# A change to a kernel

A Trainium2 kernel in raw Bass. Each change is traced through the code before it is run; then its result is given, and at the end why.

## The inputs

From the reference program:

~~~python
kernel_name = 'mk_cond_resid_d2_seqx_r2_135c8f'
~~~

The reference program's inputs, by name, type and shape:

~~~text
x: float32 [64, 128, 2048]
itok_B_0_15: int32 [64]
itok_B_78_3631: int32 [64]
L0_cond_weights: float32 [16, 128, 128]
L1_cond_log_dt: float32 [128]
L1_cond_C: float32 [128, 64, 2]
L1_cond_log_A_real: float32 [128, 64]
L1_cond_A_imag: float32 [128, 64]
L1_cond_D: float32 [128]
~~~

## The kernel

This version passes the check below. Parts that the changes do not touch are left out, as marked.

~~~python
import math
from contextlib import ExitStack
import concourse.bass as bass
from concourse import mybir
F32 = mybir.dt.float32
F16 = mybir.dt.float16
I32 = mybir.dt.int32
U8 = mybir.dt.uint8
ALU = mybir.AluOpType
ACT = mybir.ActivationFunctionType
P = 128
NB, H, T = 64, 128, 2048
NC = 16
NM = 64
Q = 256
NJ = T // Q
JJ = 2
NG = NJ // JJ
ROWS = JJ * NB
HT = H // 2
NS = 9
US = 8.0
KS = 256.0
ROUND = 1.5 * 2.0 ** 23
TWO_PI_HI = 6.28125
TWO_PI_LO = 2 * math.pi - TWO_PI_HI
LN2_HI = 0.693359375
LN2_LO = math.log(2.0) - LN2_HI
KROW = 3 * P
MUL, ADD, SUB = ALU.mult, ALU.add, ALU.subtract
TAPS = 30
PIECES = 5
WAVES = 4
XS = 6
STAGES = 4
PAIRS = H // 2
UN = 4
PEELED = 3
LOOPS = (PAIRS - 4 - PEELED + 1) // UN
def ap(t, offset, dims, parts=P, first=0):
    width = 1
    for n in t.shape[1:]:
        width *= n
    return bass.AP(t, offset + first * width, [[width, parts]] + [list(d) for d in dims])
def build(nc, x, cond, length, w_in, log_dt, c_in, log_a, a_im, d_in, out):
    u_dram = nc.dram_tensor("u_scratch", [H, ROWS, NG, Q], F32, kind="Internal")
    k_dram = nc.dram_tensor("k_scratch", [H, 2, KROW], F16, kind="Internal")
    ctx = ExitStack()
    with ctx:
        def sb(name, shape, dt, where=ctx):
            return where.enter_context(nc.sbuf_tensor(name, shape, dt))
        def sem(name):
            return ctx.enter_context(nc.semaphore(name))
        cond_sb = sb("cond_sb", [1, NB], I32)
# ... lines 55 to 58 left out
        pad = sb("pad", [P, 8], F32)
        d_col = sb("d_col", [P, 1], F32)
        ident = sb("ident", [P, P], F32)
        sign = sb("sign", [P, P], F16)
        eyes = sb("eyes", [P, 2, NM], F16)
        lam_v = sb("lam_v", [P, H, 2, 2], F16)
        mask_i = sb("mask_i", [P, Q], I32)
        mask = sb("mask", [P, NG, Q], U8)
        a_re, a_imt = (sb(f"alpha_{n}", [P, H, 16], F32) for n in ("re", "im"))
        b_re, b_imt = (sb(f"beta_{n}", [P, H, 16], F32) for n in ("re", "im"))
        mixing = ExitStack()
        w_f = sb("w_f", [P, NC, H], F32, mixing)
        x_f = [sb(f"x_f{i}", [P, T], F32, mixing) for i in range(XS)]
        stage = [sb(f"stage{i}", [P, JJ, NG, Q], F32, mixing) for i in range(STAGES)]
        w_buf = [sb(f"w_buf{i}", [P, H], F32, mixing) for i in range(XS)]
# ... lines 74 to 76 left out
        u_t = [sb(f"u_t{i}", [P, 2, 2, 2, NG * ROWS], F16, rows) for i in range(4)]
# ... lines 78 to 95 left out
        st_sb = [sb(f"st_sb{i}", [P, 2, 2, NG * ROWS], F16, tables) for i in range(2)]
        g_x = [sb(f"g_x{i}", [P, 2, Q], F32, tables) for i in range(2)]
        g_y = [sb(f"g_y{i}", [P, 2, Q], F32, tables) for i in range(2)]
        g_sb = [sb(f"g_sb{i}", [P, 2, 2, Q], F16, tables) for i in range(4)]
        gt_sb = [sb(f"gt_sb{i}", [P, 2, 2, 2, P], F16, tables) for i in range(2)]
# ... lines 101 to 110 left out
        s_re, s_im, k_a, k_b, c_top = (sb(n, [P, H], F32) for n in ("s_re", "s_im", "k_a", "k_b", "c_top"))
        k_zero = sb("k_zero", [P, 1], F32)
        k_head = sb("k_head", [P, 2, P], F16)
        k_body = [sb(f"k_body{k}", [16, 2, HT, 16], F16) for k in range(2)]
        bank = ctx.enter_context(nc.psum_tensor("bank", [P, 8, 512], F32))
        s_in = [sem(f"s_in{i}") for i in range(5)]
        s_const, s_tr, s_dve, s_pool = (sem(n) for n in ("s_const", "s_tr", "s_dve", "s_pool"))
        s_turn, s_wave, s_abs, s_wi = (sem(n) for n in ("s_turn", "s_wave", "s_abs", "s_wi"))
        s_tab, s_msk, s_zero = (sem(n) for n in ("s_tab", "s_msk", "s_zero"))
        s_km, s_kh, s_kl, s_kd = (sem(n) for n in ("s_km", "s_kh", "s_kl", "s_kd"))
        s_x = [sem(f"s_x{i}") for i in range(XS)]
        s_w = [sem(f"s_w{i}") for i in range(XS)]
        s_mm, s_ev = sem("s_mm"), sem("s_ev")
        s_us = [sem(f"s_us{i}") for i in range(STAGES)]
        s_row = [sem(f"s_row{i}") for i in range(4)]
        s_store = [sem(f"s_store{i}") for i in range(4)]
        s_t = [sem(f"s_t{i}") for i in range(4)]
        s_ut, s_uh, s_ul = (sem(n) for n in ("s_ut", "s_uh", "s_ul"))
        s_gx, s_gs, s_gh, s_g, s_lam, s_gt, s_gte = (
            sem(n) for n in ("s_gx", "s_gs", "s_gh", "s_g", "s_lam", "s_gt", "s_gte"))
        s_st, s_sth, s_stl = (sem(n) for n in ("s_st", "s_sth", "s_stl"))
        s_out, s_y, s_ov = (sem(n) for n in ("s_out", "s_y", "s_ov"))
        block = ctx.enter_context(nc.Block())
        class Chain:
            def __init__(self, eng, s):
                self.eng, self.s, self.n = eng, s, 0
            def __call__(self, ins):
                ins.then_inc(self.s, 1)
                self.n += 1
                self.eng.wait_ge(self.s, self.n)
        def slots(eng, body):
            for c in range(PEELED):
                body(0, c)
            with eng.Fori(0, LOOPS) as i:
                for c in range(PEELED, PEELED + UN):
                    body(i, c)
            for c in range(UN * LOOPS + PEELED, PAIRS + 2):
                body(0, c)
        def has(i, c):
            return not isinstance(i, int) or 0 <= c < PAIRS
        def wait(eng, s, value):
            if not isinstance(value, int) or value > 0:
                eng.wait_ge(s, value)
        def state(t, part, j):
            return ap(t, part * NG * ROWS + j * NB, [[2 * NG * ROWS, 2], [1, NB]])
        def new_state(j):
            return bank[:, 0:2, (j - 1) * NB:j * NB]
        @block.sync
        def _(sp):
            sp.dma_start(nat[0][:, 0:NM], log_a[:, :]).then_inc(s_in[0], 16)
            sp.dma_start(nat[0][:, NM:P], log_a[:, :]).then_inc(s_in[0], 16)
            sp.dma_start(nat[1][:, 0:NM], a_im[:, :]).then_inc(s_in[0], 16)
            sp.dma_start(nat[1][:, NM:P], a_im[:, :]).then_inc(s_in[0], 16)
            sp.dma_start(nat[2][:, 0:P], c_in.rearrange("h n c -> h (n c)")).then_inc(s_in[0], 16)
            sp.dma_start(nat[2][:, P:2 * P], c_in.rearrange("h n c -> h (n c)")).then_inc(s_in[0], 16)
            sp.dma_start(cond_sb[:, :], cond.rearrange("(a b) -> a b", a=1)).then_inc(s_in[3], 16)
            sp.dma_start(logs[:, 0, :], log_dt.partition_broadcast(P)).then_inc(s_in[1], 16)
            def load_x(n):
                wait(sp, s_mm, n - XS + 1)
                sp.dma_start(x_f[n % XS][:, :], x[n, :, :]).then_inc(s_x[n % XS], 16)
            def store_u(n):
                sp.wait_ge(s_ev, 2 * (n + 1))
                dst = bass.AP(u_dram, n * NG * Q, [[ROWS * NG * Q, H], [NB * NG * Q, JJ], [1, NG * Q]])
                sp.dma_start(dst, stage[n % STAGES][:, :, :, :].rearrange("p j a t -> p j (a t)"))\
                    .then_inc(s_us[n % STAGES], 16)
            for n in range(XS):
                load_x(n)
            for j in range(JJ):
                sp.dma_start(len_i[j * NB:(j + 1) * NB, :], length.rearrange("(b a) -> b a", a=1),
                             allow_slow_non_contiguous=True).then_inc(s_in[4], 16)
            sp.dma_start(d_col[:, :], d_in.rearrange("(h a) -> h a", a=1)).then_inc(s_in[4], 16)
            for n in range(NB):
                if 1 <= n <= NB - XS:
                    load_x(n + XS - 1)
                store_u(n)
            def load_u(i, c):
                wait(sp, s_ov, 4 * (UN * i + c - 3))
                sp.dma_start(u_row[c % 4][:, :, :, :].rearrange("p h g q -> p h (g q)"),
                             u_dram.ap()[bass.ds(2 * (UN * i + c), 2), :, :, :].rearrange("h p g q -> p h (g q)"))\
                    .then_inc(s_row[c % 4], 16)
            def load_toeplitz(i, c):
                wait(sp, s_out, 4 * (UN * i + c - 3))
                src = bass.AP(k_dram, (UN * i + c) * (4 * KROW), [[1, P], [KROW, 4], [1, Q]])
                sp.dma_start(toep[c % 4][:, :, :, :].rearrange("p h a t -> p (h a) t"), src)\
                    .then_inc(s_t[c % 4], 16)
            def store_out(i, c, h):
                o = 2 * (c % 2) + h
                sp.wait_ge(s_ov, 4 * (UN * i + c) + 2 * h + 2)
                for j in range(JJ):
                    dst = bass.AP(out.tensor, (2 * (UN * i + c) + h) * T + j * Q,
                                  [[H * T, NB], [JJ * Q, NG], [1, Q]])
                    sp.dma_start(dst, o_sb[o][j * NB:(j + 1) * NB, :, :]).then_inc(s_store[o], 16)
            sp.wait_ge(s_kd, 80)
            for r in range(STAGES):
                sp.wait_ge(s_us[r], 16 * len(range(r, NB, STAGES)))
            for c in range(2):
                load_u(0, c)
                load_toeplitz(0, c)
            def slot(i, c):
                if has(i, c + 2):
                    load_toeplitz(i, c + 2)
                if has(i, c - 2):
                    store_out(i, c - 2, 1)
                if has(i, c + 2):
                    load_u(i, c + 2)
                if has(i, c - 1):
                    store_out(i, c - 1, 0)
            slots(sp, slot)
            for o in range(4):
                sp.wait_ge(s_store[o], 32 * (PAIRS // 2))
        @block.gpsimd
        def _(pool):
            do = Chain(pool, s_const)
            do(pool.memset(ident[:, :], 0.0))
            do(pool.affine_select(out=ident[:, :], in_=ident[:, :], compare_op=ALU.not_equal, fill=1.0,
                                  base=0, pattern=[[-1, P]], channel_multiplier=1))
            for n in range(NS):
                do(pool.memset(p2[:, n:n + 1], 2.0 ** n))
            do(pool.memset(quarter_turn[:, :], math.pi / 2))
            do(pool.memset(sign[:, :], 0.0))
            do(pool.memset(eyes[:, :, :], 0.0))
            for lo, fill in ((0, 1.0), (NM, -1.0)):
                part = sign[lo:lo + NM, lo:lo + NM]
                do(pool.affine_select(out=part, in_=part, compare_op=ALU.not_equal, fill=fill,
                                      base=0, pattern=[[-1, NM]], channel_multiplier=1))
                for half in range(2):
                    part = eyes[lo:lo + NM, half, :]
                    do(pool.affine_select(out=part, in_=part, compare_op=ALU.not_equal, fill=1.0,
                                          base=0, pattern=[[-1, NM]], channel_multiplier=1))
            do(pool.iota(mask_i[:, :], pattern=[[1, Q]], base=0, channel_multiplier=0))
            do(pool.iota(row_i[:, :], pattern=[[0, 1]], base=0, channel_multiplier=Q // NB))
            pool.sem_inc(s_msk, 1)
            def outer(i, c):
                r, n = c % 2, UN * i + c
                wait(pool, s_g, n - 1)
                for dst, ta, tb in ((g_x, a_re, b_re), (g_y, a_imt, b_imt)):
                    for h in range(2):
                        o = (2 * n + h) * 16
                        pool.tensor_tensor(out=ap(dst[r], h * Q, [[16, 16], [1, 16]]),
                                           in0=ap(ta, o, [[1, 16], [0, 16]]),
                                           in1=ap(tb, o, [[0, 16], [1, 16]]), op=MUL).then_inc(s_gx, 1)
                pool.wait_ge(s_gx, 4 * n + 4)
                pool.tensor_tensor(out=g_x[r][:, :, :], in0=g_x[r][:, :, :], in1=g_y[r][:, :, :], op=SUB)\
                    .then_inc(s_gs, 1)
            def outer_lo(i, c):
                pool.wait_ge(s_gh, UN * i + c + 1)
                pool.tensor_tensor(out=g_sb[c % 4][:, :, 1, :], in0=g_x[c % 2][:, :, :],
                                   in1=g_sb[c % 4][:, :, 0, :], op=SUB).then_inc(s_g, 1)
            def make_lambda(i, c):
                n = UN * i + c
                wait(pool, s_st, 7 * (n - 1))
                pool.tensor_tensor(out=lam_sb[c % 2][:, :, :, :, :].rearrange("p h a k m -> p (h a) k m"),
                                   in0=ap(eyes, 0, [[0, 4], [NM, 2], [1, NM]]),
                                   in1=ap(lam_v, 8 * n, [[2, 4], [1, 2], [0, NM]]), op=MUL).then_inc(s_lam, 1)
            pool.wait_ge(s_tab, 1)
            do2 = Chain(pool, s_pool)
            for t in st_sb:
                do2(pool.memset(t[:, :, :, 0:NB], 0.0))
            pool.sem_inc(s_zero, 1)
            outer(0, 0)
            outer(0, 1)
            make_lambda(0, 0)
            for k in range(2):
                pool.wait_ge(s_kl, 2 * k + 2)
                for part in range(2):
                    dst = bass.AP(k_dram, (2 * HT * k + part) * KROW + P, [[16, 16], [2 * KROW, HT], [1, 16]])
                    pool.dma_start(dst, k_body[k][:, part, :, :]).then_inc(s_kd, 16)
            pool.wait_ge(s_kl, PIECES)
            pool.dma_start(k_dram.ap()[:, :, 0:P], k_head[:, :, :]).then_inc(s_kd, 16)
            outer_lo(0, 0)
            outer_lo(0, 1)
            def slot(i, c):
                if has(i, c + 2):
                    outer(i, c + 2)
                if has(i, c + 1):
                    make_lambda(i, c + 1)
                if has(i, c + 2):
                    outer_lo(i, c + 2)
            slots(pool, slot)
        @block.tensor
        def _(pe):
            pe.wait_ge(s_const, 2)
            pe.wait_ge(s_in[0], 96)
            srcs = [nat[0][:, 0:P], nat[1][:, 0:P],
                    ap(nat[2], 0, [[P, 2], [2, NM]]), ap(nat[2], 1, [[P, 2], [2, NM]])]
            for k, src in enumerate(srcs):
                last = pe.transpose(bank[:, 4 + k, 0:P], src, ident[:, :])
            last.then_inc(s_tr, 1)
            def taps(piece, b):
                if piece == 0:
                    pe.wait_ge(s_tab, 1)
                if piece < PIECES - 1:
                    for h in range(32):
                        last = pe.matmul(bank[0:16, b, h * 16:(h + 1) * 16], k_lhs[:, 32 * piece + h, :],
                                         b_re[:, 32 * piece + h, :], start=True, stop=True)
                else:
                    last = pe.matmul(bank[:, b, 0:1], c_top[:, :], b_re[:, 0, 0:1], start=True, stop=True)
                last.then_inc(s_km, 1)
            for n in range(NB):
                if n == 1:
                    pe.wait_ge(s_dve, 4)
                wait(pe, s_ev, 2 * (n - 1))
                piece = n - TAPS
                if 0 <= piece < PIECES:
                    taps(piece, 4 * (n % 2))
                pe.wait_ge(s_x[n % XS], 16 * (n // XS + 1))
                pe.wait_ge(s_w[n % XS], 16 * (n // XS + 1))
                for k in (1, 2, 3, 0):
                    if k == 0 and 0 <= piece < PIECES:
                        pe.wait_ge(s_kl, piece + 1)
                    last = pe.matmul(bank[:, 4 * (n % 2) + k, :], w_buf[n % XS][:, :],
                                     x_f[n % XS][:, k * 512:(k + 1) * 512], start=True, stop=True)
                last.then_inc(s_mm, 1)
            def transpose_g(i, c):
                n = UN * i + c
                pe.wait_ge(s_g, n + 1)
                wait(pe, s_gte, 2 * n)
                for h in range(2):
                    for tb in range(2):
                        for part in range(2):
                            last = pe.matmul(bank[:, 6 + h, (2 * tb + part) * P:(2 * tb + part + 1) * P],
                                             g_sb[c % 4][:, h, part, (1 - tb) * P:(2 - tb) * P], sign[:, :],
                                             start=True, stop=True)
                    last.then_inc(s_gt, 1)
            def transpose_u(i, c, k):
                q, g, n = k // NG, k % NG, UN * i + c
                if k == 0:
                    pe.wait_ge(s_row[c % 4], 16 * (i + c // 4 + 1))
                if g == 0:
                    wait(pe, s_ul, 4 * n + q - 1)
                h, tb = q // 2, q % 2
                last = pe.transpose(bank[:, 4 + q % 2, g * P:(g + 1) * P],
                                    u_row[c % 4][:, h, g, tb * P:(tb + 1) * P], ident[:, :])
                if g == NG - 1:
                    last.then_inc(s_ut, 1)
            SPLIT = ((0, 0), (1, 0), (0, 1))
            def inputs_to_state(i, c):
                n = UN * i + c
                pe.wait_ge(s_gte, 2 * n + 2)
                pe.wait_ge(s_ul, 4 * n + 4)
                wait(pe, s_stl, 7 * n)
                for h in range(2):
                    for m, (tb, (a, b)) in enumerate((tb, ab) for tb in range(2) for ab in SPLIT):
                        last = pe.matmul(bank[:, h, 0:(NJ - 1) * NB], gt_sb[c % 2][:, h, tb, a, :],
                                         u_t[c % 4][:, h, tb, b, 0:(NJ - 1) * NB],
                                         start=(m == 0), stop=(m == 5))
                last.then_inc(s_st, 1)
            def advance(i, c, j):
                n = UN * i + c
                pe.wait_ge(s_lam, n + 1)
                pe.wait_ge(s_sth, 7 * n + j)
                pe.wait_ge(s_stl, 7 * n + j)
                for h in range(2):
                    for m, (a, b) in enumerate(SPLIT):
                        last = pe.matmul(bank[:, h, j * NB:(j + 1) * NB],
                                         lam_sb[c % 2][:, h, a, :, :].rearrange("p k m -> p (k m)"),
                                         st_sb[c % 2][:, h, b, j * NB:(j + 1) * NB], start=False, stop=(m == 2),
                                         skip_group_check=True)
                last.then_inc(s_st, 1)
            def out_part(i, c, k, between):
                h, gr, n = k // NG, k % NG, UN * i + c
                u, g, t, st = u_t[c % 4], g_sb[c % 4], toep[c % 4], st_sb[c % 2]
                y, col = 2 + (k // 2) % 2, (gr % 2) * Q
                if k == 0:
                    pe.wait_ge(s_t[c % 4], 16 * (i + c // 4 + 1))
                if k % 2 == 0:
                    wait(pe, s_y, 4 * n + k // 2 - 1)
                if h == 0:
                    pe.wait_ge(s_sth, 7 * n + JJ * gr + 1)
                    pe.wait_ge(s_stl, 7 * n + JJ * gr + 1)
                first = True
                for tb in range(2):
                    for a in range(2):
                        lhs = u[:, h, tb, a, gr * ROWS:(gr + 1) * ROWS]
                        for b in range(2 - a):
                            pe.matmul(bank[:, y, col + tb * P:col + Q], lhs, t[:, h, b, 0:Q - tb * P],
                                      start=first, stop=False, skip_group_check=True)
                            if first:
                                between(2 * k)
                            first = False
                for m, (a, b) in enumerate(SPLIT):
                    last = pe.matmul(bank[:, y, col:col + Q], st[:, h, a, gr * ROWS:(gr + 1) * ROWS],
                                     g[:, h, b, :], start=False, stop=(m == 2), skip_group_check=True)
                    if m == 0:
                        between(2 * k + 1)
                if k % 2 == 1:
                    last.then_inc(s_out, 1)
            pe.wait_ge(s_ev, 2 * NB)
            transpose_g(0, 0)
            for k in range(16):
                transpose_u(0, 0, k)
            pe.wait_ge(s_zero, 1)
            def slot(i, c):
                now, before, after = has(i, c), has(i, c - 1), has(i, c + 1)
                def between(k):
                    if after:
                        transpose_u(i, c + 1, k)
                for k in range(8):
                    if k == 2 and now:
                        inputs_to_state(i, c)
                    if k == 5 and after:
                        transpose_g(i, c + 1)
                    if before:
                        out_part(i, c - 1, k, between)
                    else:
                        between(2 * k)
                        between(2 * k + 1)
                    if now and k >= 2:
                        advance(i, c, k - 1)
            slots(pe, slot)
        @block.scalar
        def _(act):
            act.dma_start(w_f[:, :, :], w_in.rearrange("s c d -> c s d")).then_inc(s_in[2], 16)
            def waves_of_turns():
                act.wait_ge(s_turn, 1)
                act.activation(waves[:, 0:NS, :], turns, ACT.Sin, scale=6.283185)
                act.activation(waves[:, 2 * NS, :], waves[:, NS, :], ACT.Sin, scale=3.1415925).then_inc(s_abs, 1)
                act.wait_ge(s_abs, 1)
                act.activation(turns, turns, ACT.Abs).then_inc(s_abs, 1)
                act.wait_ge(s_abs, 2)
                act.activation(turns, turns, ACT.Sin, scale=-6.283185, bias=quarter_turn[:, 0:1])\
                    .then_inc(s_wave, 1)
            def taps_hi(piece, b):
                act.wait_ge(s_km, piece + 1)
                half = slice(32 * (piece % 2), 32 * (piece % 2) + 32)
                act.activation(k_body[piece // 2][:, 0, half, :].rearrange("p h a -> p (h a)"),
                               bank[0:16, b, :], ACT.Copy).then_inc(s_kh, 1)
            def g_hi(i, c):
                n = UN * i + c
                act.wait_ge(s_gs, n + 1)
                wait(act, s_out, 4 * (n - 4))
                act.activation(g_sb[c % 4][:, :, 0, :], g_x[c % 2][:, :, :], ACT.Copy).then_inc(s_gh, 1)
            def load_w(n):
                sel = act.value_load(cond_sb[0:1, n:n + 1], min_val=0, max_val=NC - 1)
                wait(act, s_mm, n - XS + 1)
                act.dma_start(w_buf[n % XS][:, :], ap(w_f, sel * H, [[1, H]])).then_inc(s_w[n % XS], 16)
            act.wait_ge(s_in[3], 16)
            act.wait_ge(s_wi, 1)
            for n in range(XS):
                load_w(n)
            act.wait_ge(s_const, 12)
            for n in range(NB):
                if TAPS <= n < TAPS + PIECES - 1:
                    taps_hi(n - TAPS, 4 * (n % 2))
                act.wait_ge(s_mm, n + 1)
                wait(act, s_us[n % STAGES], 16 * (n // STAGES))
                mixed = bank[:, 4 * (n % 2):4 * (n % 2) + 4, :].rearrange("p a (j b t) -> p j a b t", b=2, t=P)
                for j in range(JJ):
                    act.activation(stage[n % STAGES][:, j, :, :].rearrange("p a (b t) -> p a b t", t=P),
                                   mixed[:, j, :, :, ::-1], ACT.Copy).then_inc(s_ev, 1)
                if n + XS < NB:
                    load_w(n + XS)
                if n == WAVES:
                    waves_of_turns()
                if n == TAPS + PIECES:
                    g_hi(0, 0)
                    g_hi(0, 1)
            def u_hi(i, c, q):
                n = UN * i + c
                act.wait_ge(s_ut, 4 * n + q + 1)
                if q == 0:
                    wait(act, s_out, 4 * (n - 3))
                act.activation(u_t[c % 4][:, q // 2, q % 2, 0, :], bank[:, 4 + q % 2, :], ACT.Copy, scale=US)\
                    .then_inc(s_uh, 1)
            def evac_gt(i, c):
                n = UN * i + c
                for h in range(2):
                    act.wait_ge(s_gt, 2 * n + h + 1)
                    wait(act, s_st, 7 * (n - 1) - 6)
                    act.activation(gt_sb[c % 2][:, h, :, :, :].rearrange("p a b m -> p (a b m)"),
                                   bank[:, 6 + h, :], ACT.Copy).then_inc(s_gte, 1)
            def state_hi(i, c, j):
                n = UN * i + c
                act.wait_ge(s_st, 7 * n + j)
                if j == 1:
                    wait(act, s_out, 4 * (n - 1))
                act.activation(state(st_sb[c % 2], 0, j), new_state(j), ACT.Copy).then_inc(s_sth, 1)
            def out_evac(i, c, v):
                n = UN * i + c
                o = 2 * (c % 2) + v // 2
                act.wait_ge(s_out, 4 * n + v + 1)
                if v % 2 == 0 and (c >= 2 or not isinstance(i, int)):
                    act.wait_ge(s_store[o], 32 * (UN // 2 * i + c // 2))
                act.activation(o_sb[o][:, 2 * (v % 2):2 * (v % 2) + 2, :].rearrange("p g t -> p (g t)"),
                               bank[:, 2 + v % 2, :], ACT.Copy, scale=1.0 / (US * KS)).then_inc(s_y, 1)
            evac_gt(0, 0)
            for q in range(3):
                u_hi(0, 0, q)
            def slot(i, c):
                for what, of, k in (("s", c - 1, 7), ("u", c, 3), ("o", c - 2, 3), ("g", c + 2, 0), ("u", c + 1, 0),
                                    ("o", c - 1, 0), ("s", c, 1), ("s", c, 2), ("u", c + 1, 1), ("s", c, 3),
                                    ("o", c - 1, 1), ("s", c, 4), ("t", c + 1, 0), ("s", c, 5), ("u", c + 1, 2),
                                    ("s", c, 6), ("o", c - 1, 2)):
                    if has(i, of):
                        if what == "s":
                            state_hi(i, of, k)
                        elif what == "u":
                            u_hi(i, of, k)
                        elif what == "o":
                            out_evac(i, of, k)
                        elif what == "g":
                            g_hi(i, of)
                        else:
                            evac_gt(i, of)
            slots(act, slot)
        @block.vector
        def _(dve):
            do = Chain(dve, s_dve)
            def ts(o, a, s1, s2, op0, op1=None):
                do(dve.tensor_scalar(o, a, s1, s2, op0, op1) if op1 else dve.tensor_scalar(o, a, s1, None, op0))
            def tt(o, a, b, op):
                do(dve.tensor_tensor(out=o, in0=a, in1=b, op=op))
            def stt(o, a, s, b, op0, op1):
                do(dve.scalar_tensor_tensor(out=o, in0=a, scalar=s, in1=b, op0=op0, op1=op1))
            def exponential(o, v, k, r, p, ki):
                ts(r, v, 88.0, -87.0, ALU.min, ALU.max)
                ts(k, r, 1 / math.log(2.0), ROUND, MUL, ADD)
                ts(k, k, ROUND, None, SUB)
                stt(r, k, -LN2_HI, r, MUL, ADD)
                stt(r, k, -LN2_LO, r, MUL, ADD)
                ts(p, r, 1 / 5040, None, MUL)
                for d in (720, 120, 24, 6, 2, 1):
                    stt(p, p, 1 / d, r, ADD, MUL)
                ts(ki, k, 127.0, 2.0 ** 23, ADD, MUL)
                stt(o, p, 1.0, ki.bitcast(F32), ADD, MUL)
            def rsqrt(y, d, t):
                ts(y.bitcast(I32), d.bitcast(I32), -0.5, float(0x5F3759DF), MUL, ADD)
                for _ in range(3):
                    tt(t, y, y, MUL)
                    tt(t, t, d, MUL)
                    ts(t, t, -0.5, 1.5, MUL, ADD)
                    tt(y, y, t, MUL)
            dve.wait_ge(s_in[2], 16)
            dve.wait_ge(s_const, 2)
            dve.tensor_tensor(out=w_f[:, :, :], in0=w_f[:, :, :], in1=ap(ident, 0, [[0, NC], [1, P]]), op=ADD)\
                .then_inc(s_wi, 1)
            dve.wait_ge(s_tr, 1)
            do(dve.tensor_copy(logs[:, 1, :], bank[:, 4, 0:P]))
            for k, t in enumerate((ai, cr, ci)):
                do(dve.tensor_copy(t[:, :], bank[:, 5 + k, 0:P]))
            dve.wait_ge(s_in[1], 16)
            exponential(exps[:, :, :], logs[:, :, :], *(t[:, :, :] for t in ex), ex_i[:, :, :])
            dt, om, cy, f = exps[:, 0, :], omega[:, :], cycles[:, :], freq[:, :]
# ... lines 554 to 560 left out
            ts(f, om, 1 / (2 * math.pi), None, MUL)
            dve.wait_ge(s_const, 12)
            tt(turns, ap(freq, 0, [[0, NS], [1, H]]), ap(p2, 0, [[1, NS], [0, H]]), MUL)
            ts(turns_r[:, :, :], turns, ROUND, ROUND, ADD, SUB)
# ... lines 565 to 578 left out
            stt(amp, p, 1.0, ki, ADD, MUL)
            dve.wait_ge(s_wave, 1)
            tt(pw_im[:, :, :], amp, waves[:, 0:NS, :], MUL)
            tt(pw_re[:, :, :], amp, waves[:, NS:2 * NS, :], MUL)
# ... lines 583 to 593 left out
            def complex_mul(o_re, o_im, x_re, x_im, y_re, y_im):
                tt(t1, x_re, y_re, MUL)
                tt(t2, x_im, y_im, MUL)
                tt(o_re, t1, t2, SUB)
                tt(t1, x_re, y_im, MUL)
                tt(t2, x_im, y_re, MUL)
                tt(o_im, t1, t2, ADD)
# ... lines 601 to 632 left out
            stt(t2, t2, 0.5, yy, MUL, MUL)
            tt(kk, t1, t2, SUB)
            tt(kk, kk, t3, MUL)
            tt(s_re[:, :], t2, kk, ADD)
            tt(t1, t1, kk, SUB)
            tt(s_im[:, :], t1, qr, MUL)
            do(dve.tensor_copy(k_a[0:NM, :], s_re[0:NM, :]))
            do(dve.tensor_copy(k_a[NM:P, :], s_im[NM:P, :]))
            ts(k_b[0:NM, :], s_im[0:NM, :], -1.0, None, MUL)
            do(dve.tensor_copy(k_b[NM:P, :], s_re[NM:P, :]))
            for lo, sg in ((0, 1.0), (NM, -1.0)):
                part = slice(lo, lo + NM)
                for t, s in ((a_re, s_re), (a_imt, s_im)):
                    ts(t[part, :, 0:1].rearrange("p h a -> p (h a)"), s[part, :], sg, None, MUL)
            do(dve.memset(b_re[0:NM, :, 0:1], 1.0))
            do(dve.memset(b_imt[0:NM, :, 0:1], 0.0))
            do(dve.memset(b_re[NM:P, :, 0:1], 0.0))
            do(dve.memset(b_imt[NM:P, :, 0:1], -1.0))
            def product(dst, p1, f1, p2_, f2, op, z0, z, hn):
                for h0 in range(0, H, hn):
                    def v(t, o):
                        return ap(t, h0 * 16 + o, [[16, hn], [1, z]])
                    def fac(t, o):
                        return ap(t, o + h0, [[1, hn], [0, z]])
                    tmp = ap(tmp_t, 0, [[z, hn], [1, z]])
                    tt(v(dst, z0), v(p1, 0), fac(*f1), MUL)
                    tt(tmp, v(p2_, 0), fac(*f2), MUL)
                    tt(v(dst, z0), v(dst, z0), tmp, op)
# ... lines 661 to 673 left out
            dve.sem_inc(s_tab, 1)
            dve.wait_ge(s_in[4], 16 * (JJ + 1))
            do(dve.tensor_copy(len_f[:, NG:NG + 1], len_i[:, :]))
            ts(d_col[:, :], d_col[:, :], KS, KS, MUL, ADD)
# ... lines 678 to 684 left out
            for piece in range(PIECES - 1):
                dve.wait_ge(s_kh, piece + 1)
                half = slice(32 * (piece % 2), 32 * (piece % 2) + 32)
                dve.tensor_tensor(out=k_body[piece // 2][:, 1, half, :].rearrange("p h a -> p (h a)"),
                                  in0=bank[0:16, 4 * ((TAPS + piece) % 2), :],
                                  in1=k_body[piece // 2][:, 0, half, :].rearrange("p h a -> p (h a)"), op=SUB)\
                    .then_inc(s_kl, 1)
            do(dve.memset(k_head[:, :, :], 0.0))
            dve.wait_ge(s_km, PIECES)
            tt(k_zero[:, 0:1], bank[:, 4 * ((TAPS + PIECES - 1) % 2), 0:1], d_col[:, :], ADD)
            do(dve.tensor_copy(k_head[:, 0, P - 1:P], k_zero[:, 0:1]))
            tt(k_head[:, 1, P - 1:P], k_zero[:, 0:1], k_head[:, 0, P - 1:P], SUB)
            dve.sem_inc(s_kl, 1)
            def u_lo(i, c, q):
                dve.wait_ge(s_uh, 4 * (UN * i + c) + q + 1)
                t = u_t[c % 4]
                dve.scalar_tensor_tensor(out=t[:, q // 2, q % 2, 1, :], in0=bank[:, 4 + q % 2, :], scalar=US,
                                         in1=t[:, q // 2, q % 2, 0, :], op0=MUL, op1=SUB).then_inc(s_ul, 1)
            def state_lo(i, c, j):
                dve.wait_ge(s_sth, 7 * (UN * i + c) + j)
                dve.tensor_tensor(out=state(st_sb[c % 2], 1, j), in0=new_state(j),
                                  in1=state(st_sb[c % 2], 0, j), op=SUB).then_inc(s_stl, 1)
            def overlay(i, c, v):
                dve.wait_ge(s_y, 4 * (UN * i + c) + v + 1)
                at = 4 * (c % 2) + v
                dve.memset(pad[0:1, at:at + 1], 0.0)
                g2 = slice(2 * (v % 2), 2 * (v % 2) + 2)
                dve.copy_predicated(o_sb[2 * (c % 2) + v // 2][:, g2, :].rearrange("p g (b t) -> p (g b) t", t=P),
                                    mask[:, g2, :].rearrange("p g (b t) -> p (g b) t", t=P),
                                    u_row[c % 4][:, v // 2, g2, :].rearrange("p g (b t) -> p (g b) t", t=P)[:, :, ::-1])\
                    .then_inc(s_ov, 1)
            for q in range(3):
                u_lo(0, 0, q)
            def slot(i, c):
                for what, of, k in (("s", c - 1, 7), ("u", c, 3), ("o", c - 2, 3), ("u", c + 1, 0), ("o", c - 1, 0),
                                    ("s", c, 1), ("s", c, 2), ("s", c, 3), ("u", c + 1, 1), ("s", c, 4),
                                    ("o", c - 1, 1), ("s", c, 5), ("u", c + 1, 2), ("s", c, 6), ("o", c - 1, 2)):
                    if has(i, of):
                        if what == "s":
                            state_lo(i, of, k)
                        elif what == "u":
                            u_lo(i, of, k)
                        else:
                            overlay(i, of, k)
            slots(dve, slot)
_INS = ["x", "itok_B_0_15", "itok_B_78_3631", "L0_cond_weights", "L1_cond_log_dt", "L1_cond_C",
        "L1_cond_log_A_real", "L1_cond_A_imag", "L1_cond_D"]
def kernel(**inputs):
# ... lines 733 to 738 left out
    for name in _INS:
        a = _np.ascontiguousarray(inputs[name])
        arrays[f"in_{name}"] = a
        args.append(nc.dram_tensor(f"in_{name}", a.shape, _mybir.dt.from_np(a.dtype), kind="ExternalInput").ap())
    shape = arrays["in_x"].shape
    args.append(nc.dram_tensor("out_0", shape, _mybir.dt.float32, kind="ExternalOutput").ap())
# ... lines 745 to 748 left out
~~~

## The check

Each version is built for the chip and then run in the instruction-level simulator with its race detector on. The run must end, and the outputs must be finite and agree with the reference within bounds. A version can fail by a data race, a semaphore race, a deadlock, NaN or inf, wrong values, a read of memory that it has not written, or a refusal by the build. The simulator fills memory that was never written with NaN and refuses most reads of bytes that still belong to an earlier tile. The race detector takes semaphore waits and drains, with what follows from them, as order. Queue order serves between TensorE's matmuls and transposes, except in the row-tile case below; on another engine it does not order a compute instruction's write after an earlier compute instruction's read, whatever the distance. It also counts as data races, when nothing orders them, two engines on one PSUM bank and 32-partition quadrant, reads included; two matmuls from different row tiles of one tiling mode into one bank and quadrant; and two Pool instructions in which different Q7 cores both read or both write the same 16 partitions, the cores being counted from each operand's start partition. A wait on an engine's compute instruction covers its earlier compute instructions. Most reads of SBUF or PSUM bytes last written under another tensor's name are refused, padding included.

## Change 1, to the kernel above

~~~diff
--- before.py
+++ after.py
@@ -59,7 +59,6 @@
         pad = sb("pad", [P, 8], F32)
         d_col = sb("d_col", [P, 1], F32)
         ident = sb("ident", [P, P], F32)
-        sign = sb("sign", [P, P], F16)
         eyes = sb("eyes", [P, 2, NM], F16)
         lam_v = sb("lam_v", [P, H, 2, 2], F16)
         mask_i = sb("mask_i", [P, Q], I32)
@@ -115,19 +114,19 @@
         bank = ctx.enter_context(nc.psum_tensor("bank", [P, 8, 512], F32))
         s_in = [sem(f"s_in{i}") for i in range(5)]
         s_const, s_tr, s_dve, s_pool = (sem(n) for n in ("s_const", "s_tr", "s_dve", "s_pool"))
-        s_turn, s_wave, s_abs, s_wi = (sem(n) for n in ("s_turn", "s_wave", "s_abs", "s_wi"))
+        s_turn, s_wave, s_abs = (sem(n) for n in ("s_turn", "s_wave", "s_abs"))
         s_tab, s_msk, s_zero = (sem(n) for n in ("s_tab", "s_msk", "s_zero"))
         s_km, s_kh, s_kl, s_kd = (sem(n) for n in ("s_km", "s_kh", "s_kl", "s_kd"))
         s_x = [sem(f"s_x{i}") for i in range(XS)]
-        s_w = [sem(f"s_w{i}") for i in range(XS)]
+        s_w = sem("s_w")
         s_mm, s_ev = sem("s_mm"), sem("s_ev")
         s_us = [sem(f"s_us{i}") for i in range(STAGES)]
         s_row = [sem(f"s_row{i}") for i in range(4)]
         s_store = [sem(f"s_store{i}") for i in range(4)]
         s_t = [sem(f"s_t{i}") for i in range(4)]
         s_ut, s_uh, s_ul = (sem(n) for n in ("s_ut", "s_uh", "s_ul"))
-        s_gx, s_gs, s_gh, s_g, s_lam, s_gt, s_gte = (
-            sem(n) for n in ("s_gx", "s_gs", "s_gh", "s_g", "s_lam", "s_gt", "s_gte"))
+        s_gx, s_gs, s_gh, s_g, s_go, s_lam, s_gt = (
+            sem(n) for n in ("s_gx", "s_gs", "s_gh", "s_g", "s_go", "s_lam", "s_gt"))
         s_st, s_sth, s_stl = (sem(n) for n in ("s_st", "s_sth", "s_stl"))
         s_out, s_y, s_ov = (sem(n) for n in ("s_out", "s_y", "s_ov"))
         block = ctx.enter_context(nc.Block())
@@ -193,6 +192,11 @@
                 src = bass.AP(k_dram, (UN * i + c) * (4 * KROW), [[1, P], [KROW, 4], [1, Q]])
                 sp.dma_start(toep[c % 4][:, :, :, :].rearrange("p h a t -> p (h a) t"), src)\
                     .then_inc(s_t[c % 4], 16)
+            def transpose_g(i, c):
+                for lo in (0, NM):
+                    sp.dma_start(gt_sb[c % 2][:, :, :, :, lo:lo + NM].rearrange("p h a b m -> p (h a b) m"),
+                                 g_sb[c % 4][NM - lo:P - lo, :, :, :].rearrange("p h a t -> p (h a t)"),
+                                 transpose=True).then_inc(s_gt, 16)
             def store_out(i, c, h):
                 o = 2 * (c % 2) + h
                 sp.wait_ge(s_ov, 4 * (UN * i + c) + 2 * h + 2)
@@ -200,6 +204,8 @@
                     dst = bass.AP(out.tensor, (2 * (UN * i + c) + h) * T + j * Q,
                                   [[H * T, NB], [JJ * Q, NG], [1, Q]])
                     sp.dma_start(dst, o_sb[o][j * NB:(j + 1) * NB, :, :]).then_inc(s_store[o], 16)
+            sp.wait_ge(s_g, 1)
+            transpose_g(0, 0)
             sp.wait_ge(s_kd, 80)
             for r in range(STAGES):
                 sp.wait_ge(s_us[r], 16 * len(range(r, NB, STAGES)))
@@ -208,11 +214,17 @@
                 load_toeplitz(0, c)
             def slot(i, c):
                 if has(i, c + 2):
-                    load_toeplitz(i, c + 2)
+                    load_u(i, c + 2)
                 if has(i, c - 2):
                     store_out(i, c - 2, 1)
+                if has(i, c + 1):
+                    wait(sp, s_st, 7 * (UN * i + c) - 6)
+                    sp.sem_inc(s_go, 1)
+                    sp.wait_ge(s_g, UN * i + c + 2)
+                    sp.sem_inc(s_go, 1)
+                    transpose_g(i, c + 1)
                 if has(i, c + 2):
-                    load_u(i, c + 2)
+                    load_toeplitz(i, c + 2)
                 if has(i, c - 1):
                     store_out(i, c - 1, 0)
             slots(sp, slot)
@@ -227,12 +239,8 @@
             for n in range(NS):
                 do(pool.memset(p2[:, n:n + 1], 2.0 ** n))
             do(pool.memset(quarter_turn[:, :], math.pi / 2))
-            do(pool.memset(sign[:, :], 0.0))
             do(pool.memset(eyes[:, :, :], 0.0))
-            for lo, fill in ((0, 1.0), (NM, -1.0)):
-                part = sign[lo:lo + NM, lo:lo + NM]
-                do(pool.affine_select(out=part, in_=part, compare_op=ALU.not_equal, fill=fill,
-                                      base=0, pattern=[[-1, NM]], channel_multiplier=1))
+            for lo in (0, NM):
                 for half in range(2):
                     part = eyes[lo:lo + NM, half, :]
                     do(pool.affine_select(out=part, in_=part, compare_op=ALU.not_equal, fill=1.0,
@@ -262,23 +270,34 @@
                 pool.tensor_tensor(out=lam_sb[c % 2][:, :, :, :, :].rearrange("p h a k m -> p (h a) k m"),
                                    in0=ap(eyes, 0, [[0, 4], [NM, 2], [1, NM]]),
                                    in1=ap(lam_v, 8 * n, [[2, 4], [1, 2], [0, NM]]), op=MUL).then_inc(s_lam, 1)
-            pool.wait_ge(s_tab, 1)
+            def weights(n):
+                sel = pool.value_load(cond_sb[0:1, n:n + 1], min_val=0, max_val=NC - 1)
+                wait(pool, s_mm, n - XS + 1)
+                pool.tensor_tensor(out=w_buf[n % XS][:, :], in0=ap(w_f, sel * H, [[1, H]]), in1=ident[:, :], op=ADD)\
+                    .then_inc(s_w, 1)
             do2 = Chain(pool, s_pool)
-            for t in st_sb:
-                do2(pool.memset(t[:, :, :, 0:NB], 0.0))
-            pool.sem_inc(s_zero, 1)
-            outer(0, 0)
-            outer(0, 1)
-            make_lambda(0, 0)
-            for k in range(2):
-                pool.wait_ge(s_kl, 2 * k + 2)
-                for part in range(2):
-                    dst = bass.AP(k_dram, (2 * HT * k + part) * KROW + P, [[16, 16], [2 * KROW, HT], [1, 16]])
-                    pool.dma_start(dst, k_body[k][:, part, :, :]).then_inc(s_kd, 16)
-            pool.wait_ge(s_kl, PIECES)
-            pool.dma_start(k_dram.ap()[:, :, 0:P], k_head[:, :, :]).then_inc(s_kd, 16)
-            outer_lo(0, 0)
-            outer_lo(0, 1)
+            pool.wait_ge(s_in[2], 16)
+            pool.wait_ge(s_in[3], 16)
+            for n in range(NB):
+                weights(n)
+                if n == TAPS:
+                    pool.wait_ge(s_tab, 1)
+                    for t in st_sb:
+                        do2(pool.memset(t[:, :, :, 0:NB], 0.0))
+                    pool.sem_inc(s_zero, 1)
+                    outer(0, 0)
+                    outer(0, 1)
+                    make_lambda(0, 0)
+                if n == TAPS + PIECES + XS:
+                    outer_lo(0, 0)
+                    outer_lo(0, 1)
+                    for k in range(2):
+                        pool.wait_ge(s_kl, 2 * k + 2)
+                        for part in range(2):
+                            dst = bass.AP(k_dram, (2 * HT * k + part) * KROW + P, [[16, 16], [2 * KROW, HT], [1, 16]])
+                            pool.dma_start(dst, k_body[k][:, part, :, :]).then_inc(s_kd, 16)
+                    pool.wait_ge(s_kl, PIECES)
+                    pool.dma_start(k_dram.ap()[:, :, 0:P], k_head[:, :, :]).then_inc(s_kd, 16)
             def slot(i, c):
                 if has(i, c + 2):
                     outer(i, c + 2)
@@ -314,44 +333,33 @@
                 if 0 <= piece < PIECES:
                     taps(piece, 4 * (n % 2))
                 pe.wait_ge(s_x[n % XS], 16 * (n // XS + 1))
-                pe.wait_ge(s_w[n % XS], 16 * (n // XS + 1))
+                pe.wait_ge(s_w, n + 1)
                 for k in (1, 2, 3, 0):
                     if k == 0 and 0 <= piece < PIECES:
                         pe.wait_ge(s_kl, piece + 1)
                     last = pe.matmul(bank[:, 4 * (n % 2) + k, :], w_buf[n % XS][:, :],
                                      x_f[n % XS][:, k * 512:(k + 1) * 512], start=True, stop=True)
                 last.then_inc(s_mm, 1)
-            def transpose_g(i, c):
-                n = UN * i + c
-                pe.wait_ge(s_g, n + 1)
-                wait(pe, s_gte, 2 * n)
-                for h in range(2):
-                    for tb in range(2):
-                        for part in range(2):
-                            last = pe.matmul(bank[:, 6 + h, (2 * tb + part) * P:(2 * tb + part + 1) * P],
-                                             g_sb[c % 4][:, h, part, (1 - tb) * P:(2 - tb) * P], sign[:, :],
-                                             start=True, stop=True)
-                    last.then_inc(s_gt, 1)
             def transpose_u(i, c, k):
                 q, g, n = k // NG, k % NG, UN * i + c
                 if k == 0:
                     pe.wait_ge(s_row[c % 4], 16 * (i + c // 4 + 1))
                 if g == 0:
-                    wait(pe, s_ul, 4 * n + q - 1)
+                    wait(pe, s_ul, 4 * n + q - 3)
                 h, tb = q // 2, q % 2
-                last = pe.transpose(bank[:, 4 + q % 2, g * P:(g + 1) * P],
+                last = pe.transpose(bank[:, 4 + q, g * P:(g + 1) * P],
                                     u_row[c % 4][:, h, g, tb * P:(tb + 1) * P], ident[:, :])
                 if g == NG - 1:
                     last.then_inc(s_ut, 1)
             SPLIT = ((0, 0), (1, 0), (0, 1))
             def inputs_to_state(i, c):
                 n = UN * i + c
-                pe.wait_ge(s_gte, 2 * n + 2)
+                pe.wait_ge(s_gt, 32 * (n + 1))
                 pe.wait_ge(s_ul, 4 * n + 4)
                 wait(pe, s_stl, 7 * n)
                 for h in range(2):
                     for m, (tb, (a, b)) in enumerate((tb, ab) for tb in range(2) for ab in SPLIT):
-                        last = pe.matmul(bank[:, h, 0:(NJ - 1) * NB], gt_sb[c % 2][:, h, tb, a, :],
+                        last = pe.matmul(bank[:, h, 0:(NJ - 1) * NB], gt_sb[c % 2][:, h, a, 1 - tb, :],
                                          u_t[c % 4][:, h, tb, b, 0:(NJ - 1) * NB],
                                          start=(m == 0), stop=(m == 5))
                 last.then_inc(s_st, 1)
@@ -396,7 +404,6 @@
                 if k % 2 == 1:
                     last.then_inc(s_out, 1)
             pe.wait_ge(s_ev, 2 * NB)
-            transpose_g(0, 0)
             for k in range(16):
                 transpose_u(0, 0, k)
             pe.wait_ge(s_zero, 1)
@@ -408,8 +415,6 @@
                 for k in range(8):
                     if k == 2 and now:
                         inputs_to_state(i, c)
-                    if k == 5 and after:
-                        transpose_g(i, c + 1)
                     if before:
                         out_part(i, c - 1, k, between)
                     else:
@@ -440,14 +445,6 @@
                 act.wait_ge(s_gs, n + 1)
                 wait(act, s_out, 4 * (n - 4))
                 act.activation(g_sb[c % 4][:, :, 0, :], g_x[c % 2][:, :, :], ACT.Copy).then_inc(s_gh, 1)
-            def load_w(n):
-                sel = act.value_load(cond_sb[0:1, n:n + 1], min_val=0, max_val=NC - 1)
-                wait(act, s_mm, n - XS + 1)
-                act.dma_start(w_buf[n % XS][:, :], ap(w_f, sel * H, [[1, H]])).then_inc(s_w[n % XS], 16)
-            act.wait_ge(s_in[3], 16)
-            act.wait_ge(s_wi, 1)
-            for n in range(XS):
-                load_w(n)
             act.wait_ge(s_const, 12)
             for n in range(NB):
                 if TAPS <= n < TAPS + PIECES - 1:
@@ -458,8 +455,6 @@
                 for j in range(JJ):
                     act.activation(stage[n % STAGES][:, j, :, :].rearrange("p a (b t) -> p a b t", t=P),
                                    mixed[:, j, :, :, ::-1], ACT.Copy).then_inc(s_ev, 1)
-                if n + XS < NB:
-                    load_w(n + XS)
                 if n == WAVES:
                     waves_of_turns()
                 if n == TAPS + PIECES:
@@ -470,15 +465,8 @@
                 act.wait_ge(s_ut, 4 * n + q + 1)
                 if q == 0:
                     wait(act, s_out, 4 * (n - 3))
-                act.activation(u_t[c % 4][:, q // 2, q % 2, 0, :], bank[:, 4 + q % 2, :], ACT.Copy, scale=US)\
+                act.activation(u_t[c % 4][:, q // 2, q % 2, 0, :], bank[:, 4 + q, :], ACT.Copy, scale=US)\
                     .then_inc(s_uh, 1)
-            def evac_gt(i, c):
-                n = UN * i + c
-                for h in range(2):
-                    act.wait_ge(s_gt, 2 * n + h + 1)
-                    wait(act, s_st, 7 * (n - 1) - 6)
-                    act.activation(gt_sb[c % 2][:, h, :, :, :].rearrange("p a b m -> p (a b m)"),
-                                   bank[:, 6 + h, :], ACT.Copy).then_inc(s_gte, 1)
             def state_hi(i, c, j):
                 n = UN * i + c
                 act.wait_ge(s_st, 7 * n + j)
@@ -493,13 +481,12 @@
                     act.wait_ge(s_store[o], 32 * (UN // 2 * i + c // 2))
                 act.activation(o_sb[o][:, 2 * (v % 2):2 * (v % 2) + 2, :].rearrange("p g t -> p (g t)"),
                                bank[:, 2 + v % 2, :], ACT.Copy, scale=1.0 / (US * KS)).then_inc(s_y, 1)
-            evac_gt(0, 0)
             for q in range(3):
                 u_hi(0, 0, q)
             def slot(i, c):
                 for what, of, k in (("s", c - 1, 7), ("u", c, 3), ("o", c - 2, 3), ("g", c + 2, 0), ("u", c + 1, 0),
                                     ("o", c - 1, 0), ("s", c, 1), ("s", c, 2), ("u", c + 1, 1), ("s", c, 3),
-                                    ("o", c - 1, 1), ("s", c, 4), ("t", c + 1, 0), ("s", c, 5), ("u", c + 1, 2),
+                                    ("o", c - 1, 1), ("s", c, 4), ("s", c, 5), ("u", c + 1, 2),
                                     ("s", c, 6), ("o", c - 1, 2)):
                     if has(i, of):
                         if what == "s":
@@ -508,10 +495,8 @@
                             u_hi(i, of, k)
                         elif what == "o":
                             out_evac(i, of, k)
-                        elif what == "g":
+                        else:
                             g_hi(i, of)
-                        else:
-                            evac_gt(i, of)
             slots(act, slot)
         @block.vector
         def _(dve):
@@ -540,10 +525,6 @@
                     tt(t, t, d, MUL)
                     ts(t, t, -0.5, 1.5, MUL, ADD)
                     tt(y, y, t, MUL)
-            dve.wait_ge(s_in[2], 16)
-            dve.wait_ge(s_const, 2)
-            dve.tensor_tensor(out=w_f[:, :, :], in0=w_f[:, :, :], in1=ap(ident, 0, [[0, NC], [1, P]]), op=ADD)\
-                .then_inc(s_wi, 1)
             dve.wait_ge(s_tr, 1)
             do(dve.tensor_copy(logs[:, 1, :], bank[:, 4, 0:P]))
             for k, t in enumerate((ai, cr, ci)):
@@ -636,13 +617,17 @@
             tt(s_re[:, :], t2, kk, ADD)
             tt(t1, t1, kk, SUB)
             tt(s_im[:, :], t1, qr, MUL)
-            do(dve.tensor_copy(k_a[0:NM, :], s_re[0:NM, :]))
-            do(dve.tensor_copy(k_a[NM:P, :], s_im[NM:P, :]))
-            ts(k_b[0:NM, :], s_im[0:NM, :], -1.0, None, MUL)
-            do(dve.tensor_copy(k_b[NM:P, :], s_re[NM:P, :]))
+            tt(t2, s_re[:, :], s_im[:, :], ADD)
+            ts(t2, t2, math.sqrt(0.5), None, MUL)
+            tt(t3, s_im[:, :], s_re[:, :], SUB)
+            ts(t3, t3, math.sqrt(0.5), None, MUL)
+            ts(k_a[0:NM, :], t3[0:NM, :], -1.0, None, MUL)
+            do(dve.tensor_copy(k_a[NM:P, :], t2[NM:P, :]))
+            ts(k_b[0:NM, :], t2[0:NM, :], -1.0, None, MUL)
+            ts(k_b[NM:P, :], t3[NM:P, :], -1.0, None, MUL)
             for lo, sg in ((0, 1.0), (NM, -1.0)):
                 part = slice(lo, lo + NM)
-                for t, s in ((a_re, s_re), (a_imt, s_im)):
+                for t, s in ((a_re, t2), (a_imt, t3)):
                     ts(t[part, :, 0:1].rearrange("p h a -> p (h a)"), s[part, :], sg, None, MUL)
             do(dve.memset(b_re[0:NM, :, 0:1], 1.0))
             do(dve.memset(b_imt[0:NM, :, 0:1], 0.0))
@@ -698,7 +683,7 @@
             def u_lo(i, c, q):
                 dve.wait_ge(s_uh, 4 * (UN * i + c) + q + 1)
                 t = u_t[c % 4]
-                dve.scalar_tensor_tensor(out=t[:, q // 2, q % 2, 1, :], in0=bank[:, 4 + q % 2, :], scalar=US,
+                dve.scalar_tensor_tensor(out=t[:, q // 2, q % 2, 1, :], in0=bank[:, 4 + q, :], scalar=US,
                                          in1=t[:, q // 2, q % 2, 0, :], op0=MUL, op1=SUB).then_inc(s_ul, 1)
             def state_lo(i, c, j):
                 dve.wait_ge(s_sth, 7 * (UN * i + c) + j)
~~~

### Trace

1. Hunks in order.
- `sign` goes. `s_wi`, `s_gte` and the `s_w[]` list go; a single `s_w` and `s_go` come.
- SP gains `transpose_g`: two DMA transposes `g_sb[c%4]` -> `gt_sb[c%2]`, each +16 on `s_gt`. `load_u` and `load_toeplitz` swap places.
- Pool drops the `sign` fills, builds `w_buf` itself (`weights`), and runs its setup work at n==30 and n==41.
- PE waits on `s_w`, loses `transpose_g`, uses banks 4+q, waits `s_gt` >= 32(n+1), indexes `gt_sb[.., h, a, 1-tb, :]`.
- Act loses `load_w` and `evac_gt`; `u_hi` reads bank 4+q.
- DVE loses the `w_f` add. `k_a`, `k_b`, `a_re`, `a_imt` come from `t2`, `t3`. `u_lo` reads bank 4+q.

2. Does `weights` read and write safely? It reads `w_f` (waits `s_in[2]` 16, the Act DMA), `cond_sb` (`s_in[3]` 16) and `ident` (Pool, each write waited by `Chain`). All operands are SBUF fp32, legal for Pool. Trip n=0: `s_mm` -5, no wait. n=6 rewrites `w_buf[0]` after `s_mm` >= 1; n=63 after `s_mm` >= 58. PE reads after `s_w` >= n+1, and `s_w` is raised only by Pool's instructions in turn. All start at partition 0, so each core owns the same rows throughout. This closes.

3. Can Pool's new order stall? At n=30 it waits `s_tab`. DVE gets there through `s_wave`, which Act gives at n=4; PE reached n=30 on weights already issued. At n=41 `s_mm` >= 36 holds first, so pieces 0..4 have passed their `s_kl` waits. `outer_lo(0, 0)` needs `s_gh` 1, from Act at n=35, whose `s_gs` 2 was supplied by the outers at n=30. No cycle. `s_const` 12 still counts 2+9+1 instructions, all before the removed fills.

4. Banks 4+q: `wait(pe, s_ul, 4 * n + q - 3)` equals 4(n-1)+q+1, exactly `u_lo(n-1, q)`, the last reader of that bank, and it follows `u_hi(n-1, q)`. For n=0 there is no wait, but `s_ev` 128 and the `s_kl` waits cover the mixing reads. The old users of banks 6 and 7 are gone. Closed.

5. Does the algebra hold? Before, `g` = [Re w; -Im w] and `sign` gave [Re w; Im w]. Now s' = s(1-i)/sqrt2, with real part `t2` and imaginary part `t3`. The swapped transpose gives [-Im w'; Re w'] = i w'. Output times input is i w'w' = ww, since i·e^(-i pi/2)=1. The taps factor must become i s': real -t3, imaginary t2. `k_a` = [-t3; t2] and `k_b` = [-t2; -t3] match the old pattern [re; im], [-im; re]. The lines that form `k_lhs` and `c_top`, and that define `t2` and `t3`, are left out, so only the pattern can be confirmed.

6. Layout: the source is 64 partitions by 1024 (h a t), the destination [128, 8, 64]. Column (h a b) of block b holds t = 128b+p, and `1 - tb` selects the block that the old `(1 - tb) * P` did. The dtype is 2-byte, 64 rows is a multiple of 16, lo=64 gives a 128-byte offset, and the queue is SP, as the Trainium skill requires for DMA transpose. All transposes are in one SP stream, so the two-stream corruption does not apply.

7. Reuse of buffers: T(c+1) overwrites `gt_sb[(c+1)%2]`, read by `inputs_to_state(c-1)`. `wait(sp, s_st, 7 * (UN * i + c) - 6)` equals 7(c-1)+1, that very instruction. `g_sb[c%4]` is rewritten after `s_out` 4(n-4), after PE waited its `s_gt`. `s_g` >= c+2 covers both the high and low halves. `s_go` has no waiter and orders nothing.

8. What does `s_gt` >= 32(n+1) prove? Is T(n) surely complete before T(n+1) can add to the same semaphore? First trip: T(0) is issued after `s_g` 1. Then SP waits `s_kd` 80 and `s_us`, loads, and in slot 0 waits `s_st` -6 (nothing) and `s_g` 2. None of these follows from `s_gt`: `s_g` 2 comes from Pool's setup. So T(1) may be issued with T(0)'s two DMAs still in flight. PE's first wait is for 32, which 16 from T(0) and 16 from T(1) can make up.

9. Middle trip, slot c=10: T(11) is issued after `s_st` >= 64, i.e. `inputs_to_state(9)`, which proves T(9) through `s_gt` 320. T(10) was issued in slot 9. Could another wait prove T(10)? `store_out(8, 1)` waits `s_ov` 36: `out_part(8)` runs in PE slot 9, before `inputs_to_state(10)` in slot 10. `s_g` 12 comes from Pool slot 9, whose `make_lambda(10)` waits `s_st` 63, pair 8's end. `load_u(12)` waits `s_ov` 36 also. `store_out(9, 0)`, which would imply slot 10's k=2 on PE, comes after T(11). So T(10) and T(11) overlap, and PE's wait for 352 may be met by a mix. Last trip, c=62, T(63): the same with T(62).

10. Does the shared SP queue close this? The Trainium skill's DMA page says completion is not FIFO per issuing engine, and that two DMAs in flight sharing one semaphore can pass a wait early; it calls for one semaphore per in-flight slot. Other repeated DMA streams here (`s_x`, `s_row`, `s_t`, `s_store`, `s_us`) keep per-slot semaphores, with each reuse behind a consumer's wait. `s_gt` does not.

11. Weighing: weights, banks, reuse and printed algebra close. The surviving fault is the single `s_gt`: transposes of two consecutive pairs can be outstanding, so different increments meet PE's wait from the first pair on. A stale read of `gt_sb` would be its consequence, a data race. The forecast is a semaphore race; the main doubt is whether the detector reads the queue's DMAs as ordered.

Verdict before the run: it fails with a semaphore race (chance of passing: 17 in 100).

### Result

The version failed with a semaphore race.

~~~text
SemaphoreRace: PE (I-2878) waits for semaphore $153 s_gt >= 64, which can be met by SP (I-329) (incremented it to 48), SP (I-330) (incremented it to 64) and also by SP (I-337) (incremented it to 80), SP (I-338) (incremented it to 96): on hardware the wait may pass after either.
~~~

## Trying a fix

Steps 8 and 9 found it: the PE wait for s_gt >= 64 belongs to pair 1; I-329 and I-330 are its transposes, while I-337 and I-338, for pair 2, are unordered with them. A repair can give each gt_sb slot its own s_gt.

~~~diff
--- before.py
+++ after.py
@@ -126,6 +126,7 @@
         s_t = [sem(f"s_t{i}") for i in range(4)]
         s_ut, s_uh, s_ul = (sem(n) for n in ("s_ut", "s_uh", "s_ul"))
-        s_gx, s_gs, s_gh, s_g, s_go, s_lam, s_gt = (
-            sem(n) for n in ("s_gx", "s_gs", "s_gh", "s_g", "s_go", "s_lam", "s_gt"))
+        s_gx, s_gs, s_gh, s_g, s_go, s_lam = (
+            sem(n) for n in ("s_gx", "s_gs", "s_gh", "s_g", "s_go", "s_lam"))
+        s_gt = [sem(f"s_gt{i}") for i in range(2)]
         s_st, s_sth, s_stl = (sem(n) for n in ("s_st", "s_sth", "s_stl"))
         s_out, s_y, s_ov = (sem(n) for n in ("s_out", "s_y", "s_ov"))
@@ -197,5 +198,5 @@
                     sp.dma_start(gt_sb[c % 2][:, :, :, :, lo:lo + NM].rearrange("p h a b m -> p (h a b) m"),
                                  g_sb[c % 4][NM - lo:P - lo, :, :, :].rearrange("p h a t -> p (h a t)"),
-                                 transpose=True).then_inc(s_gt, 16)
+                                 transpose=True).then_inc(s_gt[c % 2], 16)
             def store_out(i, c, h):
                 o = 2 * (c % 2) + h
@@ -355,5 +356,5 @@
             def inputs_to_state(i, c):
                 n = UN * i + c
-                pe.wait_ge(s_gt, 32 * (n + 1))
+                pe.wait_ge(s_gt[c % 2], 32 * (UN // 2 * i + c // 2 + 1))
                 pe.wait_ge(s_ul, 4 * n + 4)
                 wait(pe, s_stl, 7 * n)
~~~

T(n+2) is issued after inputs_to_state(n) raised s_st, and that followed the PE wait on the same slot's semaphore, so no later increment can help meet it. The two transposes of one pair are counted together to a full 32. UN is even, so slot and count agree in the loop as in the peeled slots. One semaphore more is needed where the change freed several. A hidden fault in the left-out arithmetic or in the transposed layout remains the main risk. Chance of passing: 82 in 100.

The patched version passed the check.

The run confirms that one `s_gt` per `gt_sb` slot removes the race; the patched version was not run on a chip. The patch cures the fault and adds no order: transposes of neighbouring pairs may still overlap, and all of the change stays, at the price of one semaphore. The code shows another place: SP could wait for pair n's `s_gt` count before issuing the next pair's transposes, which would give up that overlap.

## Why change 1 failed

The Trainium skill's DMA page gives the rule: two DMAs in flight that share a semaphore can pass a wait early, so each in-flight slot needs its own. Before the change `s_gt` counted PE matmuls, raised in queue order, and `s_gte` counted Act's copies, so no later pair could fill the count. On a chip the shared count could let PE read stale `gt_sb`.

The trace in hindsight. The forecast of a semaphore race was right. Step 9 decided it: T(n+1) waits for nothing that follows from T(n). Its numbers recount correctly: `s_st` 64, `s_gt` 352, `s_ov` 36. It is false, though, in saying that `inputs_to_state(9)` "proves T(9) through `s_gt` 320": T(10) is issued after `s_st` 57, before that wait need have passed, so its increments can help to meet 320 as well.

Step 8 is false in "PE's first wait is for 32, which 16 from T(0) and 16 from T(1) can make up". Before that wait PE has waited on `s_row` for `load_u(0, 0)`, issued after T(0). That load spans 128 partitions, so it uses all 16 engines, and each engine's increment lands after its earlier writes; this likely is why the checker names the wait for 64. Step 11 is false in "from the first pair on" for the same reason; the fault begins at pair 1, where the latest SP load that PE has waited for is `load_u(0, 2)`, issued before T(1).

Step 10 took the shared semaphore correctly but did not test which later SP load PE had already waited for. Step 5 rested partly on left-out lines; the patched version, with the same algebra, passed and settles that doubt.

To carry over. When successive DMAs share one semaphore, check both whether the next is issued only after the earlier wait or after the earlier DMAs' full count, and whether the waiter has already waited for a later DMA of that queue spread over all 16 engines. Where neither holds and a wait takes less than the total of the DMAs in flight, give each in-flight slot its own semaphore, or let the issuer wait for the earlier count first.
